# Start-up of the attention phase: split input and weight loads, reordered precision splits and statistics, earlier mask matmuls

A Trainium2 kernel in raw Bass, reviewed for correctness before it was run.

## The reference

~~~python
import numpy as np
import jax
import jax.numpy as jnp
def _softmax(x, axis=-1):
    return jax.nn.softmax(x, axis=axis)
def _gelu(x):
    return jax.nn.gelu(x, approximate=True)
def _silu(x):
    return jax.nn.silu(x)
def _sigmoid(x):
    return jax.nn.sigmoid(x)
def _layernorm(x, axis=-1, eps=1e-05):
    m = jnp.mean(x, axis=axis, keepdims=True)
    v = jnp.var(x, axis=axis, keepdims=True)
    return (x - m) / jnp.sqrt(v + eps)
def _scatter_add(tgt, idx, src, axis=0):
    return tgt.at[idx].add(src)
def _segment_sum(src, seg, n):
    return jax.ops.segment_sum(src, seg, n)
kernel_name = 'mk_xattn_ffn_d1_seqx_r4_6858bc'
def setup_inputs(seed: int=0):
    np.random.seed(seed)
    _w = jnp.asarray
    def _rec_inputs():
        import jax
        import jax.numpy as jnp
        _rk = jax.random.key(seed)
        x = -0.0002928 + 1 * jax.random.normal(jax.random.fold_in(_rk, 1), (8, 256, 256), jnp.float32)
        _lenS = 256 - jax.random.randint(jax.random.fold_in(_rk, 7), (8,), 0, max(1, 256 // 4) + 1, jnp.int32)
        _lenS2 = 120 - jax.random.randint(jax.random.fold_in(_rk, 8), (8,), 0, max(1, 120 // 4) + 1, jnp.int32)
        _ctx_1024P = jax.random.normal(jax.random.fold_in(_rk, 11), (8, 16, 256), jnp.float32)
        _ctx_1024c = jax.random.dirichlet(jax.random.fold_in(_rk, 511), 0.3 * jnp.ones((16,), jnp.float32), (8, 120))
        _ctx_1024t = jnp.einsum('bsk,bkd->bsd', _ctx_1024c, _ctx_1024P)
        _ctx_1024t = _ctx_1024t * jax.lax.rsqrt(jnp.mean(jnp.square(_ctx_1024t)) + 1e-12) * 0.953939
        ctx_1024 = -1.39393e-06 + 0.999914 * (_ctx_1024t + 0.3 * jax.random.normal(jax.random.fold_in(_rk, 611), (8, 120, 256), jnp.float32))
        _validS = jnp.arange(256)[None, :] < _lenS[:, None]
        _validS2 = jnp.arange(120)[None, :] < _lenS2[:, None]
        _causal = jnp.tril(jnp.ones((256, 256), dtype=bool))
        mask_BxSxS2_bk1 = jnp.broadcast_to(_validS2[:, None, :], (8, 256, 120))
        return (x, ctx_1024, mask_BxSxS2_bk1)
    x, ctx_1024, mask_BxSxS2_bk1 = _rec_inputs()
    def _L0_xattn_setup():
        import jax, jax.numpy as jnp
        import numpy as np
        B, T, C = (2, 512, 256)
        H, DQK, DV = (16, 64, 64)
        def _split_heads(x, d):
            b, t, _ = x.shape
            return x.reshape(b, t, H, d).transpose(0, 2, 1, 3)
        key = jax.random.key(seed)
        ks = jax.random.split(key, 8)
        s = 0.03
        Q = jax.random.normal(ks[0], (B, T, C), jnp.float32)
        K = jax.random.normal(ks[1], (B, T, C), jnp.float32)
        V = jax.random.normal(ks[2], (B, T, C), jnp.float32)
        mask = jnp.broadcast_to(jnp.triu(jnp.ones((T, T), bool), 1), (B, T, T))
        Wq = jax.random.normal(ks[3], (C, H * DQK), jnp.float32) * s
        Wk = jax.random.normal(ks[4], (C, H * DQK), jnp.float32) * s
        Wv = jax.random.normal(ks[5], (C, H * DV), jnp.float32) * s
        Wo = jax.random.normal(ks[6], (H * DV, C), jnp.float32) * s
        bq = jnp.zeros((H * DQK,), jnp.float32)
        bk = jnp.zeros((H * DQK,), jnp.float32)
        bv = jnp.zeros((H * DV,), jnp.float32)
        bo = jnp.zeros((C,), jnp.float32)
        return {'Q': Q, 'K': K, 'V': V, 'mask': mask, 'Wq': Wq, 'bq': bq, 'Wk': Wk, 'bk': bk, 'Wv': Wv, 'bv': bv, 'Wo': Wo, 'bo': bo}
    _L0_xattn_all = _L0_xattn_setup()
    _L0_xattn_in = {k: v for k, v in _L0_xattn_all.items() if k in ('Wq', 'bq', 'Wk', 'bk', 'Wv', 'bv', 'Wo', 'bo')}
    del _L0_xattn_all
    def _L0_ffn_setup():
        import jax, jax.numpy as jnp
        import numpy as np
        B, S, H = (2, 512, 256)
        F = 1024
        E = 8
        TOP_K = 2
        SHARED_SCALE = 0.1
        EPS = 1e-09
        def _moe_forward(x3, Wg, W1, b1, W2, b2, Ws1, bs1, Ws2, bs2):
            b, s, h = x3.shape
            x = x3.reshape(-1, h)
            T = x.shape[0]
            logits = x @ Wg
            probs = jax.nn.softmax(logits, axis=-1)
            vals, idx = jax.lax.top_k(probs, TOP_K)
            weights = vals / (jnp.sum(vals, axis=-1, keepdims=True) + EPS)
            cw = jnp.zeros((T, E), dtype=x.dtype).at[jnp.arange(T)[:, None], idx].set(weights)
            hpre = jnp.einsum('th,ehf->tef', x, W1) + b1
            act = jax.nn.silu(hpre)
            y = jnp.einsum('tef,efh->teh', act, W2) + b2
            out = jnp.einsum('te,teh->th', cw, y)
            shared = jax.nn.silu(x @ Ws1 + bs1) @ Ws2 + bs2
            out = out + SHARED_SCALE * shared
            return out.reshape(b, s, h)
        key = jax.random.key(seed)
        ks = jax.random.split(key, 10)
        sc = 0.02
        return {'hidden_states': jax.random.normal(ks[0], (B, S, H), dtype=jnp.float32), 'Wg': jax.random.normal(ks[1], (H, E), dtype=jnp.float32) * sc, 'W1': jax.random.normal(ks[2], (E, H, F), dtype=jnp.float32) * sc, 'b1': jnp.zeros((E, F), dtype=jnp.float32), 'W2': jax.random.normal(ks[3], (E, F, H), dtype=jnp.float32) * sc, 'b2': jnp.zeros((E, H), dtype=jnp.float32), 'Ws1': jax.random.normal(ks[4], (H, F), dtype=jnp.float32) * sc, 'bs1': jnp.zeros((F,), dtype=jnp.float32), 'Ws2': jax.random.normal(ks[5], (F, H), dtype=jnp.float32) * sc, 'bs2': jnp.zeros((H,), dtype=jnp.float32)}
    _L0_ffn_all = _L0_ffn_setup()
    _L0_ffn_in = {k: v for k, v in _L0_ffn_all.items() if k in ('Wg', 'W1', 'b1', 'W2', 'b2', 'Ws1', 'bs1', 'Ws2', 'bs2')}
    del _L0_ffn_all
    return {'x': x, 'ctx_1024': ctx_1024, 'mask_BxSxS2_bk1': mask_BxSxS2_bk1, 'L0_xattn_Wq': _L0_xattn_in['Wq'], 'L0_xattn_bq': _L0_xattn_in['bq'], 'L0_xattn_Wk': _L0_xattn_in['Wk'], 'L0_xattn_bk': _L0_xattn_in['bk'], 'L0_xattn_Wv': _L0_xattn_in['Wv'], 'L0_xattn_bv': _L0_xattn_in['bv'], 'L0_xattn_Wo': _L0_xattn_in['Wo'], 'L0_xattn_bo': _L0_xattn_in['bo'], 'L0_ffn_Wg': _L0_ffn_in['Wg'], 'L0_ffn_W1': _L0_ffn_in['W1'], 'L0_ffn_b1': _L0_ffn_in['b1'], 'L0_ffn_W2': _L0_ffn_in['W2'], 'L0_ffn_b2': _L0_ffn_in['b2'], 'L0_ffn_Ws1': _L0_ffn_in['Ws1'], 'L0_ffn_bs1': _L0_ffn_in['bs1'], 'L0_ffn_Ws2': _L0_ffn_in['Ws2'], 'L0_ffn_bs2': _L0_ffn_in['bs2']}
def reference(x, ctx_1024, mask_BxSxS2_bk1, L0_xattn_Wq, L0_xattn_bq, L0_xattn_Wk, L0_xattn_bk, L0_xattn_Wv, L0_xattn_bv, L0_xattn_Wo, L0_xattn_bo, L0_ffn_Wg, L0_ffn_W1, L0_ffn_b1, L0_ffn_W2, L0_ffn_b2, L0_ffn_Ws1, L0_ffn_bs1, L0_ffn_Ws2, L0_ffn_bs2):
    import jax
    import jax.numpy as jnp
    def _L0_xattn_ref(Q, K, V, mask, Wq, bq, Wk, bk, Wv, bv, Wo, bo):
        import jax, jax.numpy as jnp
        import numpy as np
        B, T, C = (2, 512, 256)
        H, DQK, DV = (16, 64, 64)
        def _split_heads(x, d):
            b, t, _ = x.shape
            return x.reshape(b, t, H, d).transpose(0, 2, 1, 3)
        q = _split_heads(Q @ Wq + bq, DQK)
        k = _split_heads(K @ Wk + bk, DQK)
        v = _split_heads(V @ Wv + bv, DV)
        scores = jnp.einsum('bhqd,bhkd->bhqk', q, k) / jnp.sqrt(jnp.float32(DQK))
        scores = jnp.where(mask[:, None, :, :], -jnp.inf, scores)
        weights = jax.nn.softmax(scores, axis=-1)
        attn = jnp.einsum('bhqk,bhkd->bhqd', weights, v)
        out = attn.transpose(0, 2, 1, 3).reshape(Q.shape[0], Q.shape[1], H * DV)
        return out @ Wo + bo
    def _L0_ffn_ref(hidden_states, Wg, W1, b1, W2, b2, Ws1, bs1, Ws2, bs2):
        import jax, jax.numpy as jnp
        import numpy as np
        B, S, H = (2, 512, 256)
        F = 1024
        E = 8
        TOP_K = 2
        SHARED_SCALE = 0.1
        EPS = 1e-09
        def _moe_forward(x3, Wg, W1, b1, W2, b2, Ws1, bs1, Ws2, bs2):
            b, s, h = x3.shape
            x = x3.reshape(-1, h)
            T = x.shape[0]
            logits = x @ Wg
            probs = jax.nn.softmax(logits, axis=-1)
            vals, idx = jax.lax.top_k(probs, TOP_K)
            weights = vals / (jnp.sum(vals, axis=-1, keepdims=True) + EPS)
            cw = jnp.zeros((T, E), dtype=x.dtype).at[jnp.arange(T)[:, None], idx].set(weights)
            hpre = jnp.einsum('th,ehf->tef', x, W1) + b1
            act = jax.nn.silu(hpre)
            y = jnp.einsum('tef,efh->teh', act, W2) + b2
            out = jnp.einsum('te,teh->th', cw, y)
            shared = jax.nn.silu(x @ Ws1 + bs1) @ Ws2 + bs2
            out = out + SHARED_SCALE * shared
            return out.reshape(b, s, h)
        return _moe_forward(hidden_states, Wg, W1, b1, W2, b2, Ws1, bs1, Ws2, bs2)
    x = x + _L0_xattn_ref(_layernorm(x, axis=-1), ctx_1024, ctx_1024, mask_BxSxS2_bk1, L0_xattn_Wq, L0_xattn_bq, L0_xattn_Wk, L0_xattn_bk, L0_xattn_Wv, L0_xattn_bv, L0_xattn_Wo, L0_xattn_bo)
    x = x + _L0_ffn_ref(_layernorm(x, axis=-1), L0_ffn_Wg, L0_ffn_W1, L0_ffn_b1, L0_ffn_W2, L0_ffn_b2, L0_ffn_Ws1, L0_ffn_bs1, L0_ffn_Ws2, L0_ffn_bs2)
    return x
_drawn_inputs = setup_inputs
def setup_inputs(seed=0):
    import zlib
    import numpy as np
    out = dict(_drawn_inputs(seed))
    spreads = {'L0_xattn_bq': (0.0, 0.61),
     'L0_xattn_bk': (0.0, 0.8),
     'L0_xattn_bv': (0.0, 0.1),
     'L0_xattn_bo': (0.0, 0.1),
     'L0_ffn_b1': (0.0, 0.334),
     'L0_ffn_b2': (0.0, 0.1),
     'L0_ffn_bs1': (0.0, 0.8),
     'L0_ffn_bs2': (0.0, 0.8)}
    factors = {'L0_ffn_Ws1': 5.721, 'L0_ffn_Ws2': 5.41}
    for name, (base, spread) in spreads.items():
        noise = np.random.default_rng([zlib.crc32(name.encode()), seed]).standard_normal(out[name].shape)
        drawn = base * np.exp(spread * noise) if base else spread * noise
        out[name] = jnp.asarray(drawn.astype(out[name].dtype))
    for name, factor in factors.items():
        out[name] = (out[name] * factor).astype(out[name].dtype)
    return out
~~~

## The kernel before

This version passed the check below.

Parts that the change does not touch are left out, as marked.

~~~python
import concourse.bass as bass
from concourse import mybir
from contextlib import ExitStack
F32 = mybir.dt.float32
F32R = mybir.dt.float32r
BF16 = mybir.dt.bfloat16
I32 = mybir.dt.int32
U32 = mybir.dt.uint32
U8 = mybir.dt.uint8
ALU = mybir.AluOpType
ACT = mybir.ActivationFunctionType
AX = mybir.AxisListType
def xattn_moe_kernel(nc, x, ctx_in, mask, wq, bq, wk, bk, wv, bv, wo, bo,
                     wg, w1, b1, w2, b2, ws1, bs1, ws2, bs2, out):
    B, S, C = x.shape
    SK = ctx_in.shape[1]
    HD = wq.shape[1]
    D = 64
    P = 128
    KC = C // P
    PAIRS = HD // P
    TILES = B * S // P
    GB = 2
    G = B // GB
    GT = TILES // G
    QT = S // P
    GW = GT * P
    N = G * PAIRS
    EPS = 1e-5
    SHARED = 0.1
    SCALE = D ** -0.5
    NE = wg.shape[1]
    F = w1.shape[2]
    NF = F // P
    TE = TILES * NE
    NBLK = 2 * TILES + NE - 1
    NOBODY = B * S
    ROW = C + 9
    MASKED = -1e30
    U = 4
    XU = 16
    WCOLS = KC * HD
    HALF = HD // 2
    NBIAS = 3 * PAIRS + NF + NE * NF
    es = ExitStack()
    with es:
        def sem(name):
            return es.enter_context(nc.semaphore(name))
        def sb(name, shape, dt, stack=es):
            return stack.enter_context(nc.sbuf_tensor(name, shape, dt))
# ... lines 51 to 103 left out
        CW = 512
        W2_PART = 2
        STEPS = NF // W2_PART
        AHEAD = 8
        NPIECES = NE * NF * C // CW
        W2_AT = [{0: 0, 1: 0, 4: 0, 5: 0, 6: 0, 12: 2, 20: 2, 26: 2}.get(n, 0 if n > 27 else 2 if n % PAIRS in (0, 7) else 1) for n in range(N)]
        assert sum(W2_AT) == NPIECES
        w2s = nc.dram_tensor("w2s", (2 * NE * P, NF * C), F32, kind="Internal").ap()
        slots = nc.dram_tensor("slots", (NBLK * P, ROW), F32, kind="Internal").ap()
# ... lines 113 to 159 left out
        ps = ExitStack()
        def pb(name):
            return ps.enter_context(nc.psum_tensor(name, [P, 512], F32))
        bank_q, bank_k, bank_m, bank_o = pb("bank_q"), pb("bank_k"), pb("bank_m"), pb("bank_o")
        bank_s = [pb("bank_s0"), pb("bank_s1")]
        bank_t = [pb("bank_t0"), pb("bank_t1")]
        ps.close()
        bank_d = [bank_q, bank_k, bank_t[0], bank_t[1]]
        bank_h, bank_x, bank_y = bank_s, bank_o, bank_m
        names = """pad padded ve brow_in b_t biased bo_in bq_s xg_in mask_in ctx_in w_hi w_lo w_lo_pool wg_in wg_s bs2_in bs2_s const zeros iot
                   ln1 xbo xt ct xt_hi xt_lo ct_hi ct_lo vp v_act v_dve mb qk_q qk_k q_s k_s
                   sc mx ex rc nrm tp pt pv a_hi a_lo wo_d x2 ln2 dv_st dv_ag dv_rs dv_ms dv_nb
                   ztp z_hi z_lo lg2 l2_s lgt lgc xb2 ws1_in ws2_in ws1_hi ws1_lo ws2_hi ws2_lo hp silu h_hi h_lo_pool h_lo_dve yp ysum outst
                   rexp rdve rpre scat placed ebready b2in we_in0 we_in1 we_ready xsT_p xsT_c g1 b1_c hsilu hh_hi_s hh_lo_s p_in0 p_in1 p_hi p_lo p_hi_out p_lo_out g2 yadd yw_s added nopped""".split()
        s = {n: sem(n) for n in names}
        wraw_in = [sem(f"wraw_in{i}") for i in range(7)]
        w1_in = [sem(f"w1_in{i}") for i in range(U)]
        xs_in = [sem(f"xs_in{i}") for i in range(XU)]
        x_v = x.rearrange("b (t p) c -> p (b t) c", p=P)
        m_v = mask.rearrange("b (t p) k -> p (b t) k", p=P)
        ctx_v = ctx_in.rearrange("b k c -> k b c")
        out_f = out.rearrange("b s c -> (b s) c")
        out_v = out.rearrange("b (t p) c -> p (b t) c", p=P)
        rows_v = lambda w: w.rearrange("(k p) n -> p k n", p=P)
        halves = lambda t, h: t[:, :].rearrange("p (k n) -> p k n", k=KC)[:, :, h * HALF:(h + 1) * HALF]
        PIECES = []
        for name, h in (("k", 0), ("q", 0), ("v", 0), ("v", 1), ("q", 1), ("k", 1)):
            src, homes = {"q": (wq, (wq_raw, wq_lo, wq_hi)), "k": (wk, (wk_raw, wk_lo, wk_hi)), "v": (wv, (wv_raw, wv_lo, wv_hi))}[name]
            PIECES.append((rows_v(src)[:, :, h * HALF:(h + 1) * HALF],) + tuple(halves(t, h) for t in homes))
        PIECES.append((rows_v(wo),) + tuple(t[:, :].rearrange("p (k n) -> p k n", n=C) for t in (wo_raw, wo_lo, wo_hi)))
        cols = lambda t, n: t[:, :].rearrange("p (k n) -> p k n", n=n)
        w1_home = [t[:, :].rearrange("p (k f) -> p k f", k=KC) for t in (wq_raw, w1b1, wo_raw, w1b3)]
        hT_hi, hT_lo = aT_hi, aT_lo
        w2_hi, w2_lo = (v[:, :, :].rearrange("p a n -> p (a n)").rearrange("p (r f c) -> p r f c", r=2, f=NF) for v in (aT_hi, aT_lo))
        ph, pl = zg_hi[:, G - 2, :, :], zg_lo[:, G - 2, :, :]
        NP = NF * C // CW
        w2_cols = lambda half, c: w2s[(half * NE + c // NP) * P:(half * NE + c // NP + 1) * P, c % NP * CW:(c % NP + 1) * CW]
        sh = xg[:, :, :].rearrange("p t c -> p (t c)").rearrange("p (r n) -> p r n", r=2)
        bqk = bias_t[:, 0:3 * PAIRS].rearrange("p (i a) -> p i a", i=3)
        bs1c = bias_t[:, 3 * PAIRS:3 * PAIRS + NF]
# ... lines 200 to 222 left out
        POOL_LO = NF + NF // 2
# ... lines 224 to 229 left out
        with nc.Block() as block:
            @block.sync
            def _(sp):
                def load_piece(i):
                    src, raw, _, _ = PIECES[i]
                    sp.dma_start(raw, src).then_inc(wraw_in[i], 16)
                def load_expert(e, part):
                    q = slice(part * W2_PART, (part + 1) * W2_PART)
                    for half, home in enumerate((w2_hi, w2_lo)):
                        sp.dma_start(home[:, e % 2, q, :].bitcast(F32), w2s[(half * NE + e) * P:(half * NE + e + 1) * P, q.start * C:q.stop * C]
                                     .rearrange("p (f c) -> p f c", c=C)).then_inc(s[("we_in0", "we_in1")[part % 2]], 16)
                def load_raw(c):
                    if c >= 2:
# ... lines 243 to 245 left out
                                 w2[c // NP].rearrange("(k p) n -> p k n", p=P)[:, q:q + CW // C, :]).then_inc(s[("p_in0", "p_in1")[c % 2]], 16)
                def store_halves(c):
                    sp.wait_ge(s["p_hi"], c + 1)
                    sp.dma_start(w2_cols(0, c), ph[:, c % 2, :].bitcast(F32)).then_inc(s["p_hi_out"], 16)
                    sp.wait_ge(s["p_lo"], c + 1)
                    sp.dma_start(w2_cols(1, c), pl[:, c % 2, :].bitcast(F32)).then_inc(s["p_lo_out"], 16)
                def store(g):
                    sp.wait_ge(s["ysum"], GT * (g + 1))
                    sp.dma_start(out_v[:, g * GT:(g + 1) * GT, :], xall[:, g * GT:(g + 1) * GT, :]).then_inc(s["outst"], 16)
                sp.dma_start(xg[:, :, :], x_v[:, 0:GT, :]).then_inc(s["xg_in"], 16)
                sp.dma_start(ctxb[:, :, :], ctx_v[:, 0:GB, :]).then_inc(s["ctx_in"], 16)
                for i in range(2):
                    load_piece(i)
                sp.dma_start(masku[:, :, :], m_v[:, 0:GT, :]).then_inc(s["mask_in"], 16)
                for i in range(2, 7):
                    load_piece(i)
                def next_group(g):
                    sp.wait_ge(s["mb"], g)
                    sp.dma_start(masku[:, :, :], m_v[:, g * GT:(g + 1) * GT, :]).then_inc(s["mask_in"], 16)
                    sp.wait_ge(s["xt"], g * KC)
                    sp.wait_ge(s["xbo"], 2 * g)
                    sp.dma_start(xg[:, :, :], x_v[:, g * GT:(g + 1) * GT, :]).then_inc(s["xg_in"], 16)
                    sp.wait_ge(s["ct"], g)
                    sp.dma_start(ctxb[:, :, :], ctx_v[:, g * GB:(g + 1) * GB, :]).then_inc(s["ctx_in"], 16)
                next_group(1)
                for c in range(2):
                    load_raw(c)
                sp.wait_ge(s["pad"], 2)
                sp.dma_start(slots.rearrange("(b p) n -> p b n", p=P), padrow[:, :].rearrange("p (a n) -> p a n", a=1)
                             .broadcast_to([P, NBLK, ROW])).then_inc(s["padded"], 16)
                for n in range(N):
                    for c in range(sum(W2_AT[:n]), sum(W2_AT[:n + 1])):
# ... lines 278 to 282 left out
                    if n == N - PAIRS:
                        sp.wait_ge(s["vp"], 4 * G)
                        sp.dma_start(cols(wv_raw, F), rows_v(ws1)).then_inc(s["ws1_in"], 16)
                sp.wait_ge(s["qk_k"], N)
                sp.dma_start(cols(wk_raw, C), rows_v(ws2)).then_inc(s["ws2_in"], 16)
                store(0)
                sp.wait_ge(s["ebready"], 1)
# ... lines 290 to 304 left out
                store(3)
                def landed(e, part):
                    sp.wait_ge(s[("we_in0", "we_in1")[part % 2]], 32 * (e * STEPS // 2 + part // 2 + 1))
                for e in range(NE):
                    if e >= 2:
                        sp.wait_ge(s["g2"], 1 + sp.value_load(startsi[0:1, e - 1:e], min_val=0, max_val=NBLK))
                    for part in range(STEPS if e else 0):
                        if part >= 2:
                            landed(e, part - 2)
                        load_expert(e, part)
                    for part in (STEPS - 2, STEPS - 1):
                        landed(e, part)
                    sp.sem_inc(s["we_ready"], 1)
                sp.wait_ge(s["outst"], 16 * G)
            @block.gpsimd
            def _(pool):
                pool.dma_start(bo_bc[:, :], bo.rearrange("(a n) -> a n", a=1).broadcast_to([P, C])).then_inc(s["bo_in"], 16)
                pool.dma_start(bs2_bc[:, :], bs2.rearrange("(a n) -> a n", a=1).broadcast_to([P, C])).then_inc(s["bs2_in"], 16)
                def rsqrt(stat):
                    pool.wait_ge(s["dv_ag"], stat * GT + GT)
                    nc.gpsimd.tensor_tensor(vareps[:, :], mv[:, :, 1], epst[:, :], ALU.add).then_inc(s["ve"], 1)
                    nc.gpsimd.tensor_tensor(mneg[:, :], mv[:, :, 0], mone[:, :], ALU.mult).then_inc(s["dv_ms"], 1)
                    pool.wait_ge(s["ve"], stat + 1)
                    if stat:
                        wait_normalized(pool, stat - 1)
                    nc.gpsimd.tensor_tensor(rstd[:, :], vareps[:, :], mhalf[:, :], ALU.pow).then_inc(s["dv_rs"], 1)
                    pool.wait_ge(s["dv_ms"], stat + 1)
                    pool.wait_ge(s["dv_rs"], stat + 1)
                    nc.gpsimd.tensor_tensor(nbias[:, :], mneg[:, :], rstd[:, :], ALU.mult).then_inc(s["dv_nb"], 1)
                def add_row(dst, src, row, done):
                    nc.gpsimd.tensor_tensor(dst, src, row[:, :].rearrange("p (a c) -> p a c", a=1).broadcast_to([P, 2, C]),
                                            ALU.add).then_inc(s[done], 1)
                def add_bo(g, h):
                    add_row(xall[:, g * GT + 2 * h:g * GT + 2 * h + 2, :], xg[:, 2 * h:2 * h + 2, :], bo_bc, "xbo")
                def add_bs2(g, h):
                    pool.wait_ge(s["ln2"], GT * (g + 1))
                    xa = xall[:, g * GT + 2 * h:g * GT + 2 * h + 2, :]
                    add_row(xa, xa, bs2_bc, "xb2")
                def piece_lo(i, part=slice(None)):
                    pool.wait_ge(s["w_hi"], i + 1 + (part.start or 0) // 2)
                    raw, low, high = (v[:, part, :] for v in PIECES[i][1:])
                    nc.gpsimd.tensor_tensor(low, raw, high.bitcast(F32), ALU.subtract).then_inc(s["w_lo_pool"], 1)
                def scale(n):
                    for h in range(2):
                        pool.wait_ge(s["rc"], 2 * n + h + 1)
                        pt = pr[:, n % 2, h, :, :]
                        nc.gpsimd.tensor_tensor(pt, pt, rsum[:, n % 2, h, :].rearrange("p (t a) -> p t a", a=1).broadcast_to([P, GT, SK]),
                                                ALU.mult).then_inc(s["nrm"], 1)
                def split_piece(c):
                    pool.wait_ge(s[("p_in0", "p_in1")[c % 2]], 16 * (c // 2 + 1))
# ... lines 355 to 359 left out
                def shared_lo(name, raw, low, high, c):
                    pool.wait_ge(s[name + "_hi"], c + 1)
                    q = slice(c * 512, (c + 1) * 512)
                    nc.gpsimd.tensor_tensor(low[:, q], raw[:, q], high[:, q].bitcast(F32), ALU.subtract).then_inc(s[name + "_lo"], 1)
                nc.gpsimd.memset(mhalf[:, :], -0.5).then_inc(s["zeros"], 1)
                nc.gpsimd.memset(mone[:, :], -1.0).then_inc(s["zeros"], 1)
                nc.gpsimd.memset(epst[:, :], EPS).then_inc(s["zeros"], 1)
                nc.gpsimd.memset(ident[:, :], 0.0).then_inc(s["zeros"], 1)
                nc.gpsimd.memset(identb[:, :], 0.0).then_inc(s["zeros"], 1)
                pool.wait_ge(s["zeros"], 5)
                for m in (ident, identb):
                    nc.gpsimd.affine_select(out=m[:, :], in_=m[:, :], compare_op=ALU.not_equal, fill=1.0, base=0,
                                            pattern=[[-1, P]], channel_multiplier=1).then_inc(s["const"], 1)
                rsqrt(0)
                for i in (2, 3):
                    piece_lo(i)
                pool.wait_ge(s["bo_in"], 16)
                pool.wait_ge(s["xg_in"], 16)
                for h in range(2):
                    add_bo(0, h)
                nc.gpsimd.iota(iotas[:, 0:NE], pattern=[[-1, NE]], base=NE, channel_multiplier=0).then_inc(s["iot"], 1)
                nc.gpsimd.iota(iotas[:, NE:NE + TILES], pattern=[[P, TILES]], base=0, channel_multiplier=1).then_inc(s["iot"], 1)
                nc.gpsimd.iota(iotas[:, NE + TILES:], pattern=[[1, NBLK]], base=0, channel_multiplier=0).then_inc(s["iot"], 1)
                nc.gpsimd.memset(onesb[:, :], 1.0).then_inc(s["iot"], 1)
                nc.gpsimd.memset(ones8[:, :], 1.0).then_inc(s["iot"], 1)
                nc.gpsimd.memset(reset[:, :, :], 1.0).then_inc(s["iot"], 1)
                nc.gpsimd.memset(padrow[:, :], 0.0).then_inc(s["pad"], 1)
                pool.wait_ge(s["iot"], 6)
                nc.gpsimd.affine_select(out=below[:, :], in_=onesb[:, :], compare_op=ALU.is_gt, fill=0.0, base=0,
                                        pattern=[[1, P]], channel_multiplier=-1).then_inc(s["iot"], 1)
                nc.gpsimd.memset(reset[:, :, 0:1], 0.0).then_inc(s["iot"], 1)
                pool.wait_ge(s["pad"], 1)
                nc.gpsimd.memset(padrow[:, C:C + 1].bitcast(I32), NOBODY).then_inc(s["pad"], 1)
                for n in range(N):
                    g, p = n // PAIRS, n % PAIRS
                    scale(n)
                    if n == 0:
                        for i in (4, 5):
                            piece_lo(i)
                    if n in (1, 4, 5, 6):
                        c = (1, 4, 5, 6).index(n)
                        piece_lo(6, slice(2 * c, 2 * c + 2))
                    if n == 2:
                        pool.wait_ge(s["bs2_s"], 1)
                    if g and p == 1:
                        rsqrt(ln2_stat(g - 1))
                    if g + 1 < G and p in (2, 3):
                        pool.wait_ge(s["xg_in"], 16 * (g + 2))
                        add_bo(g + 1, p - 2)
                    if g + 1 < G and p == 4:
                        rsqrt(ln1_stat(g + 1))
# ... lines 411 to 430 left out
                pool.wait_ge(s["yp"], 2 * GT)
                pool.wait_ge(s["padded"], 16)
                for t in range(TILES):
                    for c in range(2):
# ... lines 435 to 452 left out
            def _(dve):
                def sums(tile, tiles):
                    for t in tiles:
                        nc.vector.bn_stats(stats[:, t, :], tile(t)).then_inc(s["dv_st"], 1)
                def statistics(stat):
# ... lines 458 to 461 left out
                    for t in range(GT):
                        nc.vector.bn_aggr(mv[:, t, :], stats[:, t, :]).then_inc(s["dv_ag"], 1)
                def normalize(tile, done, stat, dst, tiles=range(GT)):
                    dve.wait_ge(s["dv_rs"], stat + 1)
                    for t in tiles:
                        nc.vector.tensor_scalar(dst(t), tile(t), mv[:, t, 0:1], rstd[:, t:t + 1],
                                                ALU.subtract, ALU.mult).then_inc(s[done], 1)
                def piece_lo(i):
                    dve.wait_ge(s["w_hi"], i + 1)
                    _, raw, low, high = PIECES[i]
                    nc.vector.tensor_tensor(low, raw, high.bitcast(F32), ALU.subtract).then_inc(s["w_lo"], 1)
                def add_mask(g):
                    if g:
                        dve.wait_ge(s["sc"], g * PAIRS)
                    dve.wait_ge(s["mask_in"], 16 * (g + 1))
                    nc.vector.tensor_scalar(maskb[:, :, :], masku[:, :, :],
                                            MASKED, None, ALU.mult).then_inc(s["mb"], 1)
                def x_turned(g):
                    for k in range(KC):
# ... lines 481 to 491 left out
                def k_out(n):
# ... lines 493 to 495 left out
                    nc.vector.tensor_scalar(kh[:, n % 2, :], bank_k[:, 0:GB * SK], bqk[:, 1, n % PAIRS:n % PAIRS + 1], None,
                                            ALU.add).then_inc(s["k_s"], 1)
                def maxima(n):
                    dve.wait_ge(s["sc"], n + 1)
# ... lines 500 to 528 left out
                def logits_out(g):
                    dve.wait_ge(s["lgt"], g + 1)
                    v = bank_m[:, 0:GT * 2 * NE].rearrange("p (t j e) -> p t e j", t=GT, j=2)
                    return nc.vector.tensor_reduce(lg[:, g * GT:(g + 1) * GT, :], v, AX.X, ALU.add)
                x_tile = lambda t: xg[:, t, :]
                def ln2_sums(g, tiles):
                    dve.wait_ge(s["x2"], 2 * g + tiles[-1] // 2 + 1)
                    sums(lambda t: xall[:, g * GT + t, :], tiles)
                def ln2(g):
                    normalize(lambda t: xall[:, g * GT + t, :], "ln2", ln2_stat(g), lambda t: xrows[:, g * GT + t, 0:C])
                dve.wait_ge(s["xg_in"], 16)
                sums(x_tile, range(GT))
                statistics(0)
                c_turned(0)
                normalize(x_tile, "ln1", 0, lambda t: xrows[:, t, 0:C])
                piece_lo(0)
                x_turned(0)
                add_mask(0)
                piece_lo(1)
                dve.wait_ge(s["biased"], 1)
                nc.vector.tensor_scalar(bqk[:, 0, :], bqk[:, 0, :], SCALE, None, ALU.mult).then_inc(s["bq_s"], 1)
                k_out(0)
                for n in range(N):
                    g, p = n // PAIRS, n % PAIRS
                    if g and p == 0:
                        k_out(n)
                    if g and p == 1:
                        k_out(n)
# ... lines 557 to 564 left out
                    if 1 <= p < PAIRS - 1 and n + 1 < N:
                        k_out(n + 1)
                    if g and g + 1 < G and p == z_pairs(g - 1)[2] + 1:
                        logits_out(g - 1).then_inc(s["lgc"], 1)
                    if n >= 2 and p >= 2:
                        a_lo(n - 2)
                    maxima(n)
                    if n == 0:
                        k_out(1)
                    if g + 1 < G and p == PAIRS - 1:
                        add_mask(g + 1)
                    if n:
                        pt_out(n - 1)
                    reciprocals(n, 0)
                    if g and p == z_pairs(g - 1)[2]:
                        logits_raw(g - 1)
                    reciprocals(n, 1)
                    if n == 0:
                        values(0, 0)
                        values(0, 1)
                    if n == 1:
                        dve.wait_ge(s["wg_in"], 17)
                        nc.vector.tensor_tensor(wg_hl[:, :, NE:], wg_raw[:, :, :], wg_hl[:, :, 0:NE].bitcast(F32), ALU.subtract).then_inc(s["wg_s"], 1)
                        dve.wait_ge(s["bs2_in"], 16)
                        nc.vector.tensor_scalar(bs2_bc[:, :], bs2_bc[:, :], SHARED, None, ALU.mult).then_inc(s["bs2_s"], 1)
                    if g and p == 1:
                        ln2_sums(g - 1, range(GT))
# ... lines 592 to 594 left out
                    if g + 1 < G and p == 3:
                        dve.wait_ge(s["xg_in"], 16 * (g + 2))
                        sums(x_tile, range(2))
                    if g + 1 < G and p == 4:
# ... lines 599 to 614 left out
                dve.wait_ge(s["pv"], N)
                dve.wait_ge(s["iot"], 8)
                link(nc.vector.tensor_copy(falling[:, :], iotas[:, 0:NE]))
                link(nc.vector.tensor_copy(xrows[:, :, C].bitcast(I32), iotas[:, NE:NE + TILES]))
# ... lines 619 to 683 left out
                def shared_sum(g):
                    for t in range(GT):
# ... lines 686 to 689 left out
                        nc.vector.scalar_tensor_tensor(out=xa, in0=bank_d[t][:, 0:C], scalar=SHARED, in1=xa,
                                                       op0=ALU.mult, op1=ALU.add).then_inc(s["ysum"], 1)
                for g in range(G):
                    for f in range(NF):
# ... lines 694 to 715 left out
                for i in range(NBLK):
# ... lines 717 to 722 left out
                    if i >= 2:
                        dve.wait_ge(s["added"], 16 * (i - 1))
                    dve.wait_ge(s["yadd"], i + 1)
                    nc.vector.tensor_scalar(yw[:, i % 2, :], yb[:, i % 2, :], xs[:, i % XU, bass.ds(e + (C + 1), 1)], None,
                                            ALU.mult).then_inc(s["yw_s"], 1)
                    if i + 2 < NBLK:
                        bias(i + 2)
            @block.scalar
            def _(act):
                row = 0
                for v in (bq, bk, bv, bs1):
                    r = v.rearrange("(a p) -> a p", p=P)
                    act.dma_start(brows[row:row + r.shape[0], :], r).then_inc(s["brow_in"], 16)
                    row += r.shape[0]
                act.dma_start(brows[row:, :], b1.rearrange("e (f p) -> (e f) p", p=P)).then_inc(s["brow_in"], 16)
                act.dma_start(wg_raw[:, :, :], wg.rearrange("(k p) n -> p k n", p=P)).then_inc(s["wg_in"], 16)
                def piece_hi(i, part=slice(None)):
                    act.wait_ge(wraw_in[i], 16)
                    nc.scalar.activation(PIECES[i][3][:, part, :], PIECES[i][1][:, part, :], ACT.Copy).then_inc(s["w_hi"], 1)
                def x_turned(g):
                    for k in range(KC):
# ... lines 744 to 751 left out
                def q_out(n):
# ... lines 753 to 755 left out
                    nc.scalar.activation(qh[:, n % 2, :], bank_q[:, :], ACT.Identity, bias=bqk[:, 0, n % PAIRS:n % PAIRS + 1],
                                         scale=SCALE).then_inc(s["q_s"], 1)
                def normalize(tile, done, stat, dst, tiles):
                    act.wait_ge(s["dv_nb"], stat + 1)
# ... lines 760 to 765 left out
                def exps(n):
                    for h in range(2):
# ... lines 768 to 770 left out
                        for t in range(GT):
                            st = (slice(None), n % 2, h, slice(t, t + 1))
                            last = nc.scalar.activation(pr[:, n % 2, h, t, :], bank_s[h][:, t * SK:(t + 1) * SK], ACT.Exp,
                                                        bias=nmax[st], accum_out=ssum[st])
# ... lines 775 to 781 left out
                        act.wait_ge(s["p_hi_out"], 16 * NPIECES)
                        act.wait_ge(s["p_lo_out"], 16 * NPIECES)
                    nc.scalar.activation(zT(0, g)[:, k, :], bank[:, :], ACT.Copy).then_inc(s["z_hi"], 1)
                def shared_hi(name, raw, high, c):
                    act.wait_ge(s[name + "_in"], 16)
                    q = slice(c * 512, (c + 1) * 512)
                    nc.scalar.activation(high[:, q], raw[:, q], ACT.Copy).then_inc(s[name + "_hi"], 1)
                c_turned(0)
                piece_hi(0)
                x_turned(0)
                piece_hi(1)
                act.wait_ge(s["b_t"], 1)
                nc.scalar.activation(bias_t[:, :], bank_s[1][:, 0:NBIAS], ACT.Copy).then_inc(s["biased"], 1)
                piece_hi(2)
                act.wait_ge(s["bq_s"], 1)
                q_out(0)
                for i in range(3, 6):
                    piece_hi(i)
                for n in range(N):
                    g, p = n // PAIRS, n % PAIRS
# ... lines 802 to 808 left out
                    if 1 <= p < PAIRS - 1:
                        q_out(n + 1)
                    if g and p == 3:
                        ln2(g - 1, range(2, GT))
                    if g + 1 < G and p == 6:
                        ln1(g + 1, range(3, GT))
                    exps(n)
                    if n == 0:
                        q_out(1)
                        values(0, 0)
                        values(0, 1)
                        act.wait_ge(s["wg_in"], 16)
                        nc.scalar.activation(wg_hl[:, :, 0:NE], wg_raw[:, :, :], ACT.Copy).then_inc(s["wg_in"], 1)
                    if n in (1, 4, 5, 6):
                        c = (1, 4, 5, 6).index(n)
                        piece_hi(6, slice(2 * c, 2 * c + 2))
                    if g + 1 < G and p == PAIRS - 2:
                        x_turned(g + 1)
                        c_turned(g + 1)
                    if g + 1 < G and p == PAIRS - 1:
                        values(g + 1, 0)
                    if g and p in z_pairs(g - 1)[0:2]:
                        z_hi(g - 1, z_pairs(g - 1).index(p), bank_m)
                    if g and p == 2:
                        ln2(g - 1, range(2))
# ... lines 834 to 894 left out
            def _(pe):
                def turn_rows(g):
                    pe.wait_ge(s["ln1"], (g + 1) * GT)
                    if g:
                        pe.wait_ge(s["q_s"], g * PAIRS)
                        pe.wait_ge(s["k_s"], g * PAIRS)
                    for k in range(KC):
                        for t in range(GT):
# ... lines 903 to 905 left out
                def turn_context(g):
                    pe.wait_ge(s["ctx_in"], 16 * (g + 1))
                    if g >= 2:
                        pe.wait_ge(s["lgc"], g - 1)
# ... lines 910 to 913 left out
                    last.then_inc(s["ct"], 1)
                def warm(times):
                    for _ in range(times):
                        nc.tensor.transpose(bank_s[0][:, 0:P], ident[:, :], ident[:, :])
                def project_values(g, h, b):
                    pe.wait_ge(s["ct_lo"], g + 1)
                    pe.wait_ge(s["w_lo_pool"], 1 + h)
                    if g and h == 0 and b == 1:
                        pe.wait_ge(s["v_act"], 2 * g + 1)
                    if h == 1 and g:
                        pe.wait_ge(s["pt"], 2 * (g * PAIRS - 1) + b + 1)
                    for k in range(KC):
                        last = three((bank_m if g or b == 0 else bank_o, bank_t[b])[h][0:SK, :],
                                     lambda lo: (cT_lo if lo else cT_hi)[:, k, b * SK:(b + 1) * SK],
                                     lambda lo: cols(wv_lo if lo else wv_hi, HD)[:, k, h * 512:(h + 1) * 512], k == 0, k == KC - 1)
                    last.then_inc(s["vp"], 1)
                def query(n):
                    g, p = n // PAIRS, n % PAIRS
                    if n:
                        pe.wait_ge(s["q_s"], n)
                    else:
                        pe.wait_ge(s["w_lo"], 2)
                    if n == PAIRS // 2:
                        pe.wait_ge(s["w_lo_pool"], 3)
                    for k in range(KC):
                        if p == 0:
                            pe.wait_ge(s["xt_lo"], g * KC + k + 1)
                        last = three(bank_q[:, :], lambda lo: cols(wq_lo if lo else wq_hi, HD)[:, k, p * P:(p + 1) * P],
                                     lambda lo: (xT_lo if lo else xT_hi)[:, k, :], k == 0, k == KC - 1)
                    last.then_inc(s["qk_q"], 1)
                def key(n):
                    g, p = n // PAIRS, n % PAIRS
                    if p == 0:
                        pe.wait_ge(s["ct_lo"], g + 1)
                    if n == 0:
                        pe.wait_ge(s["w_lo"], 1)
                    if n == PAIRS // 2:
                        pe.wait_ge(s["w_lo_pool"], 4)
                    if n:
                        pe.wait_ge(s["k_s"], n)
                    for k in range(KC):
                        last = three(bank_k[:, 0:GB * SK], lambda lo: cols(wk_lo if lo else wk_hi, HD)[:, k, p * P:(p + 1) * P],
                                     lambda lo: (cT_lo if lo else cT_hi)[:, k, :], k == 0, k == KC - 1)
                    last.then_inc(s["qk_k"], 1)
                def qk(n):
                    query(n)
                    key(n)
                def scores(n):
                    pe.wait_ge(s["q_s"], n + 1)
                    pe.wait_ge(s["k_s"], n + 1)
                    if n % PAIRS == 0:
                        pe.wait_ge(s["mb"], n // PAIRS + 1)
                    for h in range(2):
                        if n:
                            pe.wait_ge(s["ex"], 2 * (n - 1) + h + 1)
                        nc.tensor.matmul(bank_s[h][:, 0:GT * SK], identb[:, :], maskb[:, :, :], start=True, stop=False)
                    for t in range(GT):
                        b = t // QT
                        for h in range(2):
                            r = slice(h * D, (h + 1) * D)
                            last = nc.tensor.matmul(bank_s[h][:, t * SK:(t + 1) * SK], qh[r, n % 2, t * P:(t + 1) * P],
                                                    kh[r, n % 2, b * SK:(b + 1) * SK], start=False, stop=t == GT - 1)
                    last.then_inc(s["sc"], 1)
                def transposes(n):
                    for h in range(2):
                        pe.wait_ge(s["nrm"], 2 * n + h + 1)
# ... lines 980 to 1002 left out
                def project_out(g):
                    pe.wait_ge(s["w_lo_pool"], 8)
                    if g + 1 < G:
                        pe.wait_ge(s["v_dve"], 2 * g + 3)
# ... lines 1007 to 1024 left out
                def logits(g):
                    pe.wait_ge(s["z_lo"], g * KC + KC)
                    pe.wait_ge(s["wg_s"], 1)
                    for k in range(KC):
                        nc.tensor.matmul(bank_m[0:2 * NE, :], wg_hl[:, k, :], zT(0, g)[:, k, :], start=k == 0, stop=False)
                        last = nc.tensor.matmul(bank_m[0:NE, :], wg_hl[:, k, 0:NE], zT(1, g)[:, k, :], start=False, stop=k == KC - 1)
                    last.then_inc(s["lg2"], 1)
                def logits_turn(g):
# ... lines 1033 to 1035 left out
                    last.then_inc(s["lgt"], 1)
                pe.wait_ge(s["const"], 2)
                warm(10)
                turn_context(0)
                warm(14)
                turn_rows(0)
                pe.wait_ge(s["brow_in"], 80)
                nc.tensor.transpose(bank_s[1][:, 0:NBIAS], brows[:, :], ident[0:NBIAS, 0:NBIAS]).then_inc(s["b_t"], 1)
                warm(4)
                key(0)
                warm(10)
                query(0)
                for n in range(N):
                    g, p = n // PAIRS, n % PAIRS
                    more = g + 1 < G
                    scores(n)
                    if n == 0:
                        qk(1)
                        for h in range(2):
                            for b in range(GB):
# ... lines 1056 to 1111 left out
                def prefix():
                    pe.wait_ge(s["iot"], 8)
                    pe.wait_ge(s["rdve"], at_assign[0])
                    a_ = assign[:, :, :].rearrange("p e t -> p (e t)")
# ... lines 1116 to 1174 left out
_INS = ['x', 'ctx_1024', 'mask_BxSxS2_bk1'] + ['L0_xattn_' + n for n in ('Wq', 'bq', 'Wk', 'bk', 'Wv', 'bv', 'Wo', 'bo')] \
    + ['L0_ffn_' + n for n in ('Wg', 'W1', 'b1', 'W2', 'b2', 'Ws1', 'bs1', 'Ws2', 'bs2')]
def kernel(**inputs):
# ... lines 1178 to 1183 left out
    for name in _INS:
        a = _np.ascontiguousarray(inputs[name])
        arrays[f"in_{name}"] = a
        args.append(nc.dram_tensor(f"in_{name}", a.shape, _mybir.dt.from_np(a.dtype), kind="ExternalInput").ap())
    shape = inputs['x'].shape
    out = nc.dram_tensor("out_dram", shape, _mybir.dt.float32, kind="ExternalOutput").ap()
# ... lines 1190 to 1193 left out
~~~

## The change

The change shortens the time before the first attention scores. The first x tile group is loaded by two queues, and the first halves of Wq and Wk are cut into quarters, so the first two head pairs can start once a quarter has been loaded and split. Splitting of the later quarters and halves moves to places where the engines have slack, and `rstd` is computed before the negated mean. In `scores`, the additive-mask matmuls are issued ahead of the waits for Q and K, so the tensor engine does useful work while those operands are finished.

~~~diff
--- before.py
+++ after.py
@@ -165,15 +165,15 @@
         bank_t = [pb("bank_t0"), pb("bank_t1")]
         ps.close()
         bank_d = [bank_q, bank_k, bank_t[0], bank_t[1]]
         bank_h, bank_x, bank_y = bank_s, bank_o, bank_m
-        names = """pad padded ve brow_in b_t biased bo_in bq_s xg_in mask_in ctx_in w_hi w_lo w_lo_pool wg_in wg_s bs2_in bs2_s const zeros iot
+        names = """pad padded ve brow_in b_t biased bo_in bq_s xg_front xg_in mask_in ctx_in w_hi w_lo w_lo_pool wg_in wg_s bs2_in bs2_s const zeros iot
                    ln1 xbo xt ct xt_hi xt_lo ct_hi ct_lo vp v_act v_dve mb qk_q qk_k q_s k_s
                    sc mx ex rc nrm tp pt pv a_hi a_lo wo_d x2 ln2 dv_st dv_ag dv_rs dv_ms dv_nb
                    ztp z_hi z_lo lg2 l2_s lgt lgc xb2 ws1_in ws2_in ws1_hi ws1_lo ws2_hi ws2_lo hp silu h_hi h_lo_pool h_lo_dve yp ysum outst
                    rexp rdve rpre scat placed ebready b2in we_in0 we_in1 we_ready xsT_p xsT_c g1 b1_c hsilu hh_hi_s hh_lo_s p_in0 p_in1 p_hi p_lo p_hi_out p_lo_out g2 yadd yw_s added nopped""".split()
         s = {n: sem(n) for n in names}
-        wraw_in = [sem(f"wraw_in{i}") for i in range(7)]
+        wraw_in = [sem(f"wraw_in{i}") for i in range(9)]
         w1_in = [sem(f"w1_in{i}") for i in range(U)]
         xs_in = [sem(f"xs_in{i}") for i in range(XU)]
         x_v = x.rearrange("b (t p) c -> p (b t) c", p=P)
         m_v = mask.rearrange("b (t p) k -> p (b t) k", p=P)
@@ -182,11 +182,13 @@
         out_v = out.rearrange("b (t p) c -> p (b t) c", p=P)
         rows_v = lambda w: w.rearrange("(k p) n -> p k n", p=P)
         halves = lambda t, h: t[:, :].rearrange("p (k n) -> p k n", k=KC)[:, :, h * HALF:(h + 1) * HALF]
         PIECES = []
-        for name, h in (("k", 0), ("q", 0), ("v", 0), ("v", 1), ("q", 1), ("k", 1)):
+        quarters = lambda t, h: t[:, :].rearrange("p (k n) -> p k n", k=KC)[:, :, h * HALF // 2:(h + 1) * HALF // 2]
+        for name, h, part in (("k", 0, 2), ("q", 0, 2), ("v", 0, 1), ("v", 1, 1), ("q", 1, 2), ("k", 1, 2), ("q", 1, 1), ("k", 1, 1)):
             src, homes = {"q": (wq, (wq_raw, wq_lo, wq_hi)), "k": (wk, (wk_raw, wk_lo, wk_hi)), "v": (wv, (wv_raw, wv_lo, wv_hi))}[name]
-            PIECES.append((rows_v(src)[:, :, h * HALF:(h + 1) * HALF],) + tuple(halves(t, h) for t in homes))
+            width = HALF // part
+            PIECES.append((rows_v(src)[:, :, h * width:(h + 1) * width],) + tuple((halves, quarters)[part - 1](t, h) for t in homes))
         PIECES.append((rows_v(wo),) + tuple(t[:, :].rearrange("p (k n) -> p k n", n=C) for t in (wo_raw, wo_lo, wo_hi)))
         cols = lambda t, n: t[:, :].rearrange("p (k n) -> p k n", n=n)
         w1_home = [t[:, :].rearrange("p (k f) -> p k f", k=KC) for t in (wq_raw, w1b1, wo_raw, w1b3)]
         hT_hi, hT_lo = aT_hi, aT_lo
@@ -251,14 +253,14 @@
                     sp.dma_start(w2_cols(1, c), pl[:, c % 2, :].bitcast(F32)).then_inc(s["p_lo_out"], 16)
                 def store(g):
                     sp.wait_ge(s["ysum"], GT * (g + 1))
                     sp.dma_start(out_v[:, g * GT:(g + 1) * GT, :], xall[:, g * GT:(g + 1) * GT, :]).then_inc(s["outst"], 16)
-                sp.dma_start(xg[:, :, :], x_v[:, 0:GT, :]).then_inc(s["xg_in"], 16)
+                sp.dma_start(xg[:, 0:2, :], x_v[:, 0:2, :]).then_inc(s["xg_front"], 16)
                 sp.dma_start(ctxb[:, :, :], ctx_v[:, 0:GB, :]).then_inc(s["ctx_in"], 16)
                 for i in range(2):
                     load_piece(i)
                 sp.dma_start(masku[:, :, :], m_v[:, 0:GT, :]).then_inc(s["mask_in"], 16)
-                for i in range(2, 7):
+                for i in range(2, 9):
                     load_piece(i)
                 def next_group(g):
                     sp.wait_ge(s["mb"], g)
                     sp.dma_start(masku[:, :, :], m_v[:, g * GT:(g + 1) * GT, :]).then_inc(s["mask_in"], 16)
@@ -322,13 +324,13 @@
                 pool.dma_start(bs2_bc[:, :], bs2.rearrange("(a n) -> a n", a=1).broadcast_to([P, C])).then_inc(s["bs2_in"], 16)
                 def rsqrt(stat):
                     pool.wait_ge(s["dv_ag"], stat * GT + GT)
                     nc.gpsimd.tensor_tensor(vareps[:, :], mv[:, :, 1], epst[:, :], ALU.add).then_inc(s["ve"], 1)
-                    nc.gpsimd.tensor_tensor(mneg[:, :], mv[:, :, 0], mone[:, :], ALU.mult).then_inc(s["dv_ms"], 1)
                     pool.wait_ge(s["ve"], stat + 1)
                     if stat:
                         wait_normalized(pool, stat - 1)
                     nc.gpsimd.tensor_tensor(rstd[:, :], vareps[:, :], mhalf[:, :], ALU.pow).then_inc(s["dv_rs"], 1)
+                    nc.gpsimd.tensor_tensor(mneg[:, :], mv[:, :, 0], mone[:, :], ALU.mult).then_inc(s["dv_ms"], 1)
                     pool.wait_ge(s["dv_ms"], stat + 1)
                     pool.wait_ge(s["dv_rs"], stat + 1)
                     nc.gpsimd.tensor_tensor(nbias[:, :], mneg[:, :], rstd[:, :], ALU.mult).then_inc(s["dv_nb"], 1)
                 def add_row(dst, src, row, done):
@@ -373,8 +375,9 @@
                 rsqrt(0)
                 for i in (2, 3):
                     piece_lo(i)
                 pool.wait_ge(s["bo_in"], 16)
+                pool.wait_ge(s["xg_front"], 16)
                 pool.wait_ge(s["xg_in"], 16)
                 for h in range(2):
                     add_bo(0, h)
                 nc.gpsimd.iota(iotas[:, 0:NE], pattern=[[-1, NE]], base=NE, channel_multiplier=0).then_inc(s["iot"], 1)
@@ -393,13 +396,13 @@
                 for n in range(N):
                     g, p = n // PAIRS, n % PAIRS
                     scale(n)
                     if n == 0:
-                        for i in (4, 5):
+                        for i in (6, 7):
                             piece_lo(i)
                     if n in (1, 4, 5, 6):
                         c = (1, 4, 5, 6).index(n)
-                        piece_lo(6, slice(2 * c, 2 * c + 2))
+                        piece_lo(8, slice(2 * c, 2 * c + 2))
                     if n == 2:
                         pool.wait_ge(s["bs2_s"], 1)
                     if g and p == 1:
                         rsqrt(ln2_stat(g - 1))
@@ -535,17 +538,19 @@
                     dve.wait_ge(s["x2"], 2 * g + tiles[-1] // 2 + 1)
                     sums(lambda t: xall[:, g * GT + t, :], tiles)
                 def ln2(g):
                     normalize(lambda t: xall[:, g * GT + t, :], "ln2", ln2_stat(g), lambda t: xrows[:, g * GT + t, 0:C])
+                dve.wait_ge(s["xg_front"], 16)
+                sums(x_tile, range(2))
                 dve.wait_ge(s["xg_in"], 16)
-                sums(x_tile, range(GT))
+                sums(x_tile, range(2, GT))
                 statistics(0)
                 c_turned(0)
                 normalize(x_tile, "ln1", 0, lambda t: xrows[:, t, 0:C])
                 piece_lo(0)
+                piece_lo(1)
                 x_turned(0)
                 add_mask(0)
-                piece_lo(1)
                 dve.wait_ge(s["biased"], 1)
                 nc.vector.tensor_scalar(bqk[:, 0, :], bqk[:, 0, :], SCALE, None, ALU.mult).then_inc(s["bq_s"], 1)
                 k_out(0)
                 for n in range(N):
@@ -570,8 +575,10 @@
                         a_lo(n - 2)
                     maxima(n)
                     if n == 0:
                         k_out(1)
+                        piece_lo(4)
+                        piece_lo(5)
                     if g + 1 < G and p == PAIRS - 1:
                         add_mask(g + 1)
                     if n:
                         pt_out(n - 1)
@@ -728,8 +735,9 @@
                     if i + 2 < NBLK:
                         bias(i + 2)
             @block.scalar
             def _(act):
+                act.dma_start(xg[:, 2:, :], x_v[:, 2:GT, :]).then_inc(s["xg_in"], 16)
                 row = 0
                 for v in (bq, bk, bv, bs1):
                     r = v.rearrange("(a p) -> a p", p=P)
                     act.dma_start(brows[row:row + r.shape[0], :], r).then_inc(s["brow_in"], 16)
@@ -787,10 +795,10 @@
                     q = slice(c * 512, (c + 1) * 512)
                     nc.scalar.activation(high[:, q], raw[:, q], ACT.Copy).then_inc(s[name + "_hi"], 1)
                 c_turned(0)
                 piece_hi(0)
+                piece_hi(1)
                 x_turned(0)
-                piece_hi(1)
                 act.wait_ge(s["b_t"], 1)
                 nc.scalar.activation(bias_t[:, :], bank_s[1][:, 0:NBIAS], ACT.Copy).then_inc(s["biased"], 1)
                 piece_hi(2)
                 act.wait_ge(s["bq_s"], 1)
@@ -814,15 +822,17 @@
                         ln1(g + 1, range(3, GT))
                     exps(n)
                     if n == 0:
                         q_out(1)
+                        piece_hi(6)
+                        piece_hi(7)
                         values(0, 0)
                         values(0, 1)
                         act.wait_ge(s["wg_in"], 16)
                         nc.scalar.activation(wg_hl[:, :, 0:NE], wg_raw[:, :, :], ACT.Copy).then_inc(s["wg_in"], 1)
                     if n in (1, 4, 5, 6):
                         c = (1, 4, 5, 6).index(n)
-                        piece_hi(6, slice(2 * c, 2 * c + 2))
+                        piece_hi(8, slice(2 * c, 2 * c + 2))
                     if g + 1 < G and p == PAIRS - 2:
                         x_turned(g + 1)
                         c_turned(g + 1)
                     if g + 1 < G and p == PAIRS - 1:
@@ -932,8 +942,10 @@
                     if n:
                         pe.wait_ge(s["q_s"], n)
                     else:
                         pe.wait_ge(s["w_lo"], 2)
+                    if n == 2:
+                        pe.wait_ge(s["w_lo"], 3)
                     if n == PAIRS // 2:
                         pe.wait_ge(s["w_lo_pool"], 3)
                     for k in range(KC):
                         if p == 0:
@@ -946,8 +958,10 @@
                     if p == 0:
                         pe.wait_ge(s["ct_lo"], g + 1)
                     if n == 0:
                         pe.wait_ge(s["w_lo"], 1)
+                    if n == 2:
+                        pe.wait_ge(s["w_lo"], 4)
                     if n == PAIRS // 2:
                         pe.wait_ge(s["w_lo_pool"], 4)
                     if n:
                         pe.wait_ge(s["k_s"], n)
@@ -958,16 +972,16 @@
                 def qk(n):
                     query(n)
                     key(n)
                 def scores(n):
-                    pe.wait_ge(s["q_s"], n + 1)
-                    pe.wait_ge(s["k_s"], n + 1)
                     if n % PAIRS == 0:
                         pe.wait_ge(s["mb"], n // PAIRS + 1)
                     for h in range(2):
                         if n:
                             pe.wait_ge(s["ex"], 2 * (n - 1) + h + 1)
                         nc.tensor.matmul(bank_s[h][:, 0:GT * SK], identb[:, :], maskb[:, :, :], start=True, stop=False)
+                    pe.wait_ge(s["q_s"], n + 1)
+                    pe.wait_ge(s["k_s"], n + 1)
                     for t in range(GT):
                         b = t // QT
                         for h in range(2):
                             r = slice(h * D, (h + 1) * D)
@@ -1042,9 +1056,9 @@
                 pe.wait_ge(s["brow_in"], 80)
                 nc.tensor.transpose(bank_s[1][:, 0:NBIAS], brows[:, :], ident[0:NBIAS, 0:NBIAS]).then_inc(s["b_t"], 1)
                 warm(4)
                 key(0)
-                warm(10)
+                warm(2)
                 query(0)
                 for n in range(N):
                     g, p = n // PAIRS, n % PAIRS
                     more = g + 1 < G
~~~

## The check

The check is the build for the chip, then a run in the instruction-level simulator with its race detector on. The run must end, and the outputs must be finite and agree with the reference within bounds. The ways it can end:

A. it passes
B. a data race: two accesses to the same memory (SBUF, PSUM or DRAM) that nothing orders, a PSUM bank conflict among them
C. a semaphore race: a wait that different increments can meet, or an increment or clear that is not ordered with a wait and can change what the wait sees
D. deadlock or hang: instructions wait on each other for ever, whether the build finds the cycle, the simulator stops, or the run times out
E. NaN or inf turns up in an output or on the way
F. wrong values: finite, but they differ from the reference by more than the check allows
G. a read of memory that was never written or still holds another tile's data, or an access out of bounds
H. the build refuses the kernel: no space, an operand or instruction that the hardware rules do not allow, or a check of the builder such as low-precision accumulation
I. the chip stops the program with an error

## The review, before the run

**Weight pieces.** The new order is k quarter 0, q quarter 0, v0, v1, q quarter 1, k quarter 1, q half 1, k half 1, wo. With `HALF` = 512 a quarter is 256 columns, which is two pairs, so quarters cover pairs 0–1 and 2–3 and half 1 covers pairs 4–7.
- ScalarE raises `w_hi` in index order 0..7, then four times for piece 8. `piece_lo(8, ...)` waits for 9 to 12, which matches.
- VectorE raises `w_lo` for pieces 0, 1, 4, 5. `query(0)` waits 2, `key(0)` waits 1, `query(2)` waits 3 and `key(2)` waits 4. All are right.
- GpSimd raises `w_lo_pool` for 2, 3, 6, 7 and then four wo parts. The waits 1+h, 3, 4 and 8 still name the right pieces.
- No cycle: VectorE's `piece_lo(4)` and `piece_lo(5)` need `piece_hi(4)` and `piece_hi(5)`, which ScalarE runs before its loop. GpSimd's `piece_lo(6)` needs only ScalarE's n == 0 work after `q_out(1)`.

**x load.** The front half raises `xg_front` and the back half raises `xg_in`. VectorE waits for each before the matching `sums`, and GpSimd waits for both before `add_bo(0, h)`. The second `xg_in` increment is issued by SP after `xbo` ≥ 2, hence after the first has landed. Two queues raise the semaphore, but in order.

**rsqrt.** `mneg` now reads `mv` after `dv_rs` is raised, so `dv_rs` alone no longer protects `mv`. GpSimd itself waits on `dv_ms` before `nbias`. VectorE reaches `bn_aggr` for stat 1 after `pt_out(3)`, whose chain runs through `nrm` from a later GpSimd instruction. Later stats include ScalarE normalizations that wait on `dv_nb`. Safe.

**Semaphore count.** About 135 in all, under the 256 the Trainium skill overview gives.

**PSUM `bank_s`, the least trusted place.** For n ≥ 1 the mask matmul still waits for `ex` ≥ 2(n-1)+h+1, so the previous scores have been read. For n = 0 there is no `ex` wait, and `bank_s[1]` is not idle. PE put the bias transpose there: `nc.tensor.transpose(bank_s[1][:, 0:NBIAS], ...)`, with NBIAS = 24+8+64 = 96 columns. ScalarE reads it with `nc.scalar.activation(bias_t[:, :], bank_s[1][:, 0:NBIAS], ACT.Copy)`, raising `biased`.

The old `scores(0)` first waited for `q_s` ≥ 1. ScalarE raises that in `q_out(0)`, after the bias copy, so that wait also protected the bank. Now `matmul(bank_s[1][:, 0:GT * SK], identb, maskb, start=True)` writes columns 0–479 on all partitions before that wait.

The waits PE passes between the transpose and this matmul are these:
- `ct_lo` ≥ 1 and `w_lo` ≥ 1, 2 imply at most ScalarE's `c_turned(0)`, `piece_hi(0)` and `piece_hi(1)`, all before the bias copy.
- `xt_lo` ≥ 1, 2 implies at most ScalarE's `x_turned(0)`, also before the copy.
- `mb` ≥ 1 comes from `add_mask(0)`, which VectorE runs before `dve.wait_ge(s["biased"], 1)`.

None carries an edge from the bias read to the PE write. The two accesses share a bank, partitions and columns. The Trainium skill's PSUM page says a PE write and a ScalarE read on one bank and quadrant must be guarded by semaphore.

In practice ScalarE probably finishes first, because `query(0)` runs matmuls after the last `xt_lo`. Values would therefore likely be right, but a detector that follows ordering edges has none here. Putting the `q_s` wait, or a `biased` wait at n = 0, before the h = 1 mask matmul would close it.

**Numerics and build.** The arithmetic and operand shapes are otherwise the same kinds as before.

Chances: A 9%, B 82%, C 2%, D 2%, E 1%, F 2%, G 1%, H 1%, I 0%.

Forecast: B

## The result

The version failed with a data race.

~~~text
PsumBankConflict: PSUM bank conflict (core 0): PE WRITE(bank_s1) and the earlier Activation READ(bank_s1) both use PSUM bank 5, partitions 0-31, and nothing orders them: the earlier instruction is Activation instruction #13 and engine PE is only synchronized with Activation instructions through #12. Two engines may not access one 2048-byte PSUM bank within the same 32-partition quadrant at the same time, reads included and whether or not their bytes overlap (here partitions 0-127 on Activation and 0-127 on PE): the bank is one single-ported RAM per partition and the hardware does not arbitrate. On trn2 the NEFF runs to completion and NRT reports TRAINIUM_NC_ERROR_TYPE_PSUM_COLLISION (NRT_EXEC_COMPLETED_WITH_ERR, code 1004), a colliding read can return corrupted data and a colliding Activation or DVE write is mostly dropped; measured for every pairing of a PE write, an Activation read or write and a DVE read or write in one block, clean across quadrants and across banks. Order the two with a semaphore wait, or put them on different banks. (neuron-cc's scheduler fences such pairs, in a pass concourse does not run; Tile serializes the accesses to each PSUM bank.)
Prior Instruction I-4163 : ACT Activation wait:S[b_t]>=1 out=[dt.float32@bias_t_set:[[96, 128], [1, 96]]] in=[dt.float32@bank_s1_set:[[512, 128], [1, 96]], 0, 1, 0] func=ActivationFunctionType.Copy  update:S[biased]++1
Current Instruction I-6319 :  PE Matmult out=[dt.float32@bank_s1_set:[[512, 128], [1, 480]]] in=[dt.bfloat16@maskb_set:[[480, 128], [1, 480]], dt.bfloat16@identb_set:[[128, 128], [1, 128]]] start_tensor_calc=True stop_tensor_calc=False tile_size=(128, 128) tile_position=(0, 0) 
~~~

## The repair

A later version passed the same check. Against the failing version:

~~~diff
--- before.py
+++ after.py
@@ -969,18 +969,20 @@
                         last = three(bank_k[:, 0:GB * SK], lambda lo: cols(wk_lo if lo else wk_hi, HD)[:, k, p * P:(p + 1) * P],
                                      lambda lo: (cT_lo if lo else cT_hi)[:, k, :], k == 0, k == KC - 1)
                     last.then_inc(s["qk_k"], 1)
                 def qk(n):
                     query(n)
                     key(n)
                 def scores(n):
                     if n % PAIRS == 0:
                         pe.wait_ge(s["mb"], n // PAIRS + 1)
+                    if n == 0:
+                        pe.wait_ge(s["biased"], 1)
                     for h in range(2):
                         if n:
                             pe.wait_ge(s["ex"], 2 * (n - 1) + h + 1)
                         nc.tensor.matmul(bank_s[h][:, 0:GT * SK], identb[:, :], maskb[:, :, :], start=True, stop=False)
                     pe.wait_ge(s["q_s"], n + 1)
                     pe.wait_ge(s["k_s"], n + 1)
                     for t in range(GT):
                         b = t // QT
                         for h in range(2):
~~~

## Why

The fault is the move of two waits in `scores`. Before the change, `pe.wait_ge(s["q_s"], n + 1)` and `pe.wait_ge(s["k_s"], n + 1)` stood ahead of everything else. Now the mask matmuls come first, and the two waits follow them.

The bank in question has an earlier user. PE places the transposed biases in it with `nc.tensor.transpose(bank_s[1][:, 0:NBIAS], ...)`. ScalarE then reads them with `nc.scalar.activation(bias_t[:, :], bank_s[1][:, 0:NBIAS], ACT.Copy)` and raises `biased`. NBIAS is 24 + 8 + 64 = 96, the width of the prior instruction in the message. The current instruction writes 480 columns, which is `GT * SK` = 4 × 120, with `identb` and `maskb` as operands. It is the mask matmul for h = 1.

It belongs to the trip n = 0. For every later trip the loop first waits for `ex` ≥ 2(n-1)+h+1. ScalarE raises `ex` from `exps`, which stands after the bias copy in its program. For n = 0 the line `if n:` skips that wait.

The old `q_s` wait had covered n = 0. ScalarE runs the bias copy, then `piece_hi(2)`, then waits for `bq_s`, then runs `q_out(0)`, which raises `q_s`. So `q_s` ≥ 1 on PE implied that the copy was done. `k_s` ≥ 1 implied it too, because VectorE waits for `biased` before `k_out(0)`.

What PE now holds before the matmul is weaker:
- `w_lo` ≥ 2 leads back to `piece_hi(1)` on ScalarE.
- `xt_lo` leads back at most to `x_turned(0)`.
- `mb` ≥ 1 comes from `add_mask(0)`, which VectorE runs before its wait for `biased`.

All of these precede the bias copy. The message agrees: the copy is Activation instruction #13, and PE is synchronized only through #12.

The repair adds two lines, `if n == 0:` and `pe.wait_ge(s["biased"], 1)`, ahead of the mask loop. `biased` is raised by the reading instruction itself, so the matmul cannot start until the read has completed. This orders the two accesses and so cures the fault. It does not deadlock: the repaired version passed, and PE raises `b_t`, which the copy waits for, well before `scores(0)`.

The wait also holds back the h = 0 matmul. That one did not need it for this conflict, since the earlier writes to `bank_s[0]` visible here are PE's own `warm` transposes. A wait placed only before the h = 1 matmul should serve as well; not run.

The repair leaves the rest of the change alone: quarter pieces, the split x load, the order inside `rsqrt`, the moved `piece_hi` and `piece_lo` calls, and the shorter `warm`. With the two added lines the version passes, so none of these needed correction under this check. Moving `piece_hi(1)` ahead of `x_turned(0)` did not remove the order either, since both stood before the bias copy in the old program too.

The evidence does not settle how close in time the two accesses come, nor whether any bias value would have been wrong.

## On a chip

Yes, it could do harm. The message and the Trainium skill's PSUM page both say that a PE write and a ScalarE read of one bank and quadrant at the same time raise a collision error and can corrupt the read. A matmul that ran wholly ahead would overwrite the biases before they were copied. Whether the two would actually meet on a chip is not run.

## The review in hindsight

The review was right in both letter and place. The deciding step was to ask what the moved `q_s` wait had protected besides Q itself. It noted that the old "`scores(0)` first waited for `q_s` ≥ 1" and that ScalarE raises this after the bias copy. It then listed each remaining wait on PE and traced it to a point before that copy. The message's "through #12" against #13 confirms that list.

One flaw is small. "In practice ScalarE probably finishes first" and "Values would therefore likely be right" rest on no count of cycles. The forecast did not depend on them.

## What to carry to other kernels

When a wait is moved later, list every access it ordered, including those on buffers its name does not mention. Here a wait for Q also kept a scratch use of a PSUM bank apart from the next matmul into it. Check the first trip of a loop separately, because guards such as `if n:` leave it to whatever set-up code ran before. In PSUM, order by bank and quadrant, and prefer a wait on a semaphore that the reading instruction itself raises on completion; an increment on a trailing sequencer instruction such as a nop can fire while the read is still in flight.
